# A change to a kernel

A Trainium2 kernel in raw Bass. Each change is traced through the code before it is run; then its result is given, and at the end why.

## The inputs

From the reference program:

~~~python
kernel_name = 'mk_adaln_d2_jaxref_r8_912b45'
~~~

The reference program's inputs, by name, type and shape:

~~~text
L0_attn_x: float32 [2, 2048, 128]
L0_attn_Wq: float32 [128, 128]
L0_attn_Wk: float32 [128, 128]
L0_attn_Wv: float32 [128, 128]
L0_ffn_w_gate: float32 [352, 128]
L0_ffn_w_up: float32 [352, 128]
L0_ffn_w_down: float32 [128, 352]
L0_c: float32 [2, 128]
L0_wmod: float32 [128, 768]
L1_attn_qk: float32 [128, 128]
L1_attn_ov: float32 [128, 128]
L1_ffn_gate_w: float32 [8, 128]
L1_ffn_lb_bias: float32 [8]
L1_ffn_expert_gate_w: float32 [8, 64, 128]
L1_ffn_expert_up_w: float32 [8, 64, 128]
L1_ffn_expert_down_w: float32 [8, 128, 64]
L1_ffn_shared_gate_w: float32 [128, 128]
L1_ffn_shared_up_w: float32 [128, 128]
L1_ffn_shared_down_w: float32 [128, 128]
L1_c: float32 [2, 128]
L1_wmod: float32 [128, 768]
~~~

## The kernel

This version passes the check below. Parts that the changes do not touch are left out, as marked.

~~~python
from contextlib import ExitStack
import concourse.bass as bass
import numpy as np
from concourse import mybir
P = 128
BATCH, SEQ, D = 2, 2048, 128
TILES = SEQ // P
GROUP = 4
GROUPS = TILES // GROUP
BANK = 512
INNER = 352
BLOCK = 16
EXPERTS, EI, SI = 8, 64, 128
PAIRS = EXPERTS // 2
UNITS = PAIRS + 1
K_TILES = -(-INNER // P)
K_SIZE = [min(P, INNER - k * P) for k in range(K_TILES)]
LN_EPS = 1e-5
BIG = 1e30
ROUND = 1.5 * 2.0 ** 22
TIES_DOWN = 1.0 - 2.0 ** -22
EXPONENT = 0x7F800000
# ... lines 23 to 25 left out
AX = mybir.AxisListType
F32, BF16, I32 = mybir.dt.float32, mybir.dt.bfloat16, mybir.dt.int32
# ... lines 28 to 53 left out
FFN_LAG, DOWN_LAG = 6, 8
# ... lines 55 to 99 left out
def build(nc, x, cos, sin, wq, wk, wv, w_gate, w_up, w_down, c0, wmod0, qk, ov, gate_w, lb_bias,
          e_gate, e_up, e_down, s_gate, s_up, s_down, c1, wmod1, out):
    ctx = ExitStack()
    with ctx:
        def sb(name, shape, dt=F32):
            return ctx.enter_context(nc.sbuf_tensor(name, shape, dt))
        def sem(name):
            return ctx.enter_context(nc.semaphore(name))
# ... lines 108 to 110 left out
        RAW = ["c", "wq", "wk", "wv", "gate_w"]
        raw = sb("raw", [P, len(RAW), P])
        RAW_AT = {name: n for n, name in enumerate(RAW)}
# ... lines 114 to 118 left out
        wv_s = sb("wv_s", [P, BATCH, P])
        FP4_W = 2 * K_TILES * P + INNER
        FP4_BLOCKS = FP4_W // BLOCK
        fp4_s = sb("fp4_s", [P, 3, FP4_BLOCKS])
        ov_raw = sb("ov_raw", [P, P])
        wqT, wqrT, wkT, wkrT = (sb(n, [P, P]) for n in ("wqT", "wqrT", "wkT", "wkrT"))
        wv_g = sb("wv_g", [P, BATCH, P])
        qk_sb = sb("qk_sb", [P, P])
        ov_g = sb("ov_g", [P, BATCH, P])
        w_guT = sb("w_guT", [P, 2 * INNER])
        w_dg = sb("w_dg", [P, BATCH, K_TILES, P])
        router_T = sb("router_T", [P, EXPERTS])
        lb_row = sb("lb_row", [P, EXPERTS])
        silu_c = sb("silu_c", [P, 2 * BATCH])
        mod_row = sb("mod_row", [P, BATCH, 2, P])
        ga1_row = sb("ga1_row", [P, BATCH, P])
        COLUMNS = ((0, 0), (0, 1), (1, 0), (1, 1), (1, 3), (1, 4), (1, 5), (0, 2), (0, 5))
        GB1, GA0, GB0 = 6, 7, 8
        mod_col = sb("mod_col", [P, BATCH, len(COLUMNS)])
        ident = sb("ident", [P, P])
        ident_b = sb("ident_b", [P, P], BF16)
        ones = sb("ones", [P, P])
# ... lines 141 to 151 left out
        tick = sb("tick", [P, 1])
# ... lines 153 to 155 left out
        mod_next = sb("mod_next", [P, len(COLUMNS)])
        mod_now = sb("mod_now", [P, len(COLUMNS)])
        hT = sb("hT", [P, SEQ])
        hT_all = sb("hT_all", [P, BATCH * SEQ])
        fp4_raw, fp4_abs = hT_all[:, 0:FP4_W], hT_all[:, FP4_W:2 * FP4_W]
        q_parts, k_parts, h_parts = ([sb(f"{n}_high", [P, SEQ], F32R), sb(f"{n}_low", [P, SEQ], F32R)]
                                     for n in ("q", "k", "h"))
        rope_t = sb("rope_t", [P, 4, BANK])
# ... lines 164 to 171 stand in the diff
        row_max = sb("row_max", [P, 2, GROUP])
        neg_max = sb("neg_max", [P, 2])
        rsum = sb("rsum", [P, 2])
        xq = sb("xq", [P, GROUP * P])
        qa = sb("qa", [P, BANK])
        qp = sb("qp", [P, BANK])
        ha = sb("ha", [P, INNER])
        hp = sb("hp", [P, INNER])
# ... lines 180 to 196 left out
        MOE_DEPTH = 4
        moe_s, moe_y = (probs[:, 0, n * 2 * BANK:(n + 1) * 2 * BANK].rearrange("p (k n) -> p k n", n=BANK)
                        for n in range(2))
        moe_h = probs[:, 1, :].rearrange("p (k n) -> p k n", n=BANK)
        moe_h_parts = [t[:].rearrange("p (k n) -> p k n", n=BANK) for t in k_parts]
        moe_in = q_parts[0][:].rearrange("p (k part n) -> p k part n", part=2, n=BANK)
        moe_w = [t[:, 0:3 * UNITS * P] for t in h_parts]
        DOWN_AT = 2 * UNITS * P
        ps = ctx.enter_context(nc.psum_tensor("ps", [P, 8 * BANK], F32))
# ... lines 206 to 215 stand in the diff
        x_first_loaded = sem("x_first_loaded")
        rope_first_loaded = sem("rope_first_loaded")
        fp4_w_loaded = sem("fp4_w_loaded")
# ... lines 219 to 222 left out
        consts = sem("consts")
        zeroed = sem("zeroed")
        setup_act = sem("setup_act")
        setup_dve = sem("setup_dve")
# ... lines 227 to 232 stand in the diff
        xn0_ready = sem("xn0_ready")
        proj_ready = sem("proj_ready")
        v_proj_ready = sem("v_proj_ready")
        roped = sem("roped")
        q_ready = sem("q_ready")
# ... lines 238 to 247 left out
        copied = sem("copied")
# ... lines 249 to 293 left out
        fp4_at = {"g": 0, "u": K_TILES * P, "d": 2 * K_TILES * P}
        def fp4_rows(name):
# ... lines 296 to 321 stand in the diff
                sp.dma_start(fp4_raw[:, at:at + whole * P].rearrange("p (k h) -> p k h", h=P),
                             w[0:whole * P, :].rearrange("(k p) h -> p k h", p=P)).then_inc(fp4_w_loaded, 16)
                sp.dma_start(fp4_raw[0:INNER - whole * P, at + whole * P:at + (whole + 1) * P],
# ... lines 325 to 335 stand in the diff
                for g in range(EDGE_TILE // GROUP, GROUPS):
                    sp.wait_ge(v_ready, b * 2 * GROUPS + g + 1)
                    if b and g == EDGE_TILE // GROUP:
                        sp.wait_ge(x_attn, (b - 1) * SLOTS + TILES)
                    done = b * (GROUPS - EDGE_TILE // GROUP) + g - EDGE_TILE // GROUP
                    if done:
                        sp.wait_ge(v_edge_loaded, 16 * done)
                    tiles = slice(g * GROUP - EDGE_TILE, (g + 1) * GROUP - EDGE_TILE)
                    sp.dma_start(v_edge[P - 1:P, tiles, :], v_sb[0:1, g * GROUP:(g + 1) * GROUP, :]).then_inc(v_edge_loaded, 16)
            EDGES = BATCH * (GROUPS - EDGE_TILE // GROUP)
            sp.wait_ge(v_edge_loaded, 16 * EDGES)
            sp.wait_ge(x_attn, (BATCH - 1) * SLOTS + TILES)
            for n, (shared, pairs) in enumerate(((s_gate, e_gate), (s_up, e_up), (s_down, e_down))):
# ... lines 349 to 353 left out
                else:
                    sp.dma_start(moe_raw[:, at + 1:at + UNITS, :].rearrange("h q (a i) -> h (q a) i", a=2),
                                 pairs.rearrange("e h i -> h e i")).then_inc(moe_w_loaded, 16)
            for b in range(BATCH):
                for g in range(GROUPS):
                    sp.wait_ge(out_ready, b * GROUPS + g + 1)
                    sp.dma_start(out_view[:, bass.ds(b * TILES + g * GROUP, GROUP), :],
                                 x_sb[:, bass.ds(b * TILES + g * GROUP, GROUP), :]).then_inc(out_stored, 16)
            sp.wait_ge(out_stored, 16 * BATCH * GROUPS)
# ... lines 363 to 368 stand in the diff
                pool.memset(fp4_raw[K_SIZE[-1]:P, at:at + P], 0.0).then_inc(zeroed, 1)
            pool.wait_ge(zeroed, 3)
            pool.memset(mask0[:], 0.0).then_inc(zeroed, 1)
            pool.memset(mask1[:], 0.0).then_inc(zeroed, 1)
            pool.memset(half[:], -0.5).then_inc(zeroed, 1)
            pool.memset(ones[:], 1.0).then_inc(zeroed, 1)
            pool.memset(v_sb[:, :, P:V_W], 1.0).then_inc(zeroed, 1)
            pool.memset(unpick[:], 0.0).then_inc(zeroed, 1)
# ... lines 377 to 384 stand in the diff
                               pattern=[[-1, P]], channel_multiplier=1).then_inc(consts, 1)
            uv = unpick[:].rearrange("p q (a i) -> p q a i", a=2)
            pool.affine_select(out=uv, in_=uv, compare_op=ALU.not_equal, fill=-BIG, base=0,
                               pattern=[[-2, PAIRS], [-1, 2], [0, EI]], channel_multiplier=1).then_inc(consts, 1)
            pool.wait_ge(consts, 4)
            pool.tensor_copy(ident_b[:], ident[:]).then_inc(consts, 1)
# ... lines 391 to 393 left out
            def scale_and_shift(kinds, n):
                rows = slice(0, kinds)
# ... lines 396 to 398 left out
                pool.tensor_scalar(minus_mean[:, rows, :], mv[:, rows, :, 0], -1.0, None, ALU.mult)
                pool.tensor_tensor(rstd[:, rows, :], veps[:, rows, :], half[:, rows, :], ALU.pow).then_inc(rstd_ready[0], 1)
                pool.wait_ge(rstd_ready[0], n)
                pool.tensor_tensor(shift[:, rows, :], minus_mean[:, rows, :], rstd[:, rows, :],
                                   ALU.mult).then_inc(shift_ready, 1)
# ... lines 404 to 415 stand in the diff
                    first = b * TILES + g * GROUP
                    def add_shift(t):
                        pool.wait_ge(h_scaled, first + t + 1)
                        pool.tensor_tensor(tiles[t], tiles[t], mod_row_now[:, 0, :], ALU.add).then_inc(h_shifted, 1)
                    for t in range(GROUP):
                        pool.wait_ge(xn1_ready, first + t + 1)
                        pool.tensor_tensor(tiles[t], tiles[t], mod_row_now[:, 1, :], ALU.mult).then_inc(h_scaled, 1)
# ... lines 423 to 468 left out
                for s in range(SLOTS):
# ... lines 470 to 487 left out
                        scale_and_shift(1 + (at(NORM2_SLOT) is not None), b * 2 * GROUPS + s // GROUP + 1)
                    if at(NORM2_SLOT + 2) is not None:
# ... lines 490 to 515 stand in the diff
                mm.then_inc(turned, 1)
# ... lines 517 to 550 stand in the diff
                start, width = score_chunks(layer, i)[c]
                last = c == len(score_chunks(layer, i)) - 1
                full = width // P * P
                tile = slice(i * P, (i + 1) * P)
                def products(cols, stop):
                    passes = ((0, 0), (0, 1), (1, 0))
                    for n, (q, k) in enumerate(passes):
                        mm = pe.matmul(ps[:, cols], q_parts[q][:, tile], keys[k][:, cols],
                                       start=(n == 0), stop=(stop and n == len(passes) - 1))
                    return mm
                beyond = 2 if width > full else 0
                within = beyond if full < BANK and edge_by_vector(layer, i) else 0
                mm = products(slice(start, start + full + within), not last)
                if last:
                    mm = pe.matmul(ps[:, start + full - P:start + full + within], ident_b[:],
                                   (mask0, mask1)[layer][:, 0:P + within], start=False, stop=True)
                    if beyond > within:
                        alone = slice(start + full, start + full + 2)
                        products(alone, False)
                        mm = pe.matmul(ps[:, alone], ident_b[:], mask0[:, P:P + 2], start=False, stop=True)
                mm.then_inc(scores_ready, 1)
            def project_v_of(batch, g, weights):
                for t in range(GROUP):
                    mm = pe.matmul(bank(UP, t * P, (t + 1) * P), hT[:, (g * GROUP + t) * P:(g * GROUP + t + 1) * P],
                                   weights[:, bass.ds(batch, 1), :].rearrange("p a n -> p (a n)"),
                                   start=True, stop=True)
                mm.then_inc(v_proj_ready, 1)
            def first_values_and_scores(b, batch):
                pe.wait_ge(roped, (b + 1) * 4 * GROUPS + 4)
# ... lines 580 to 587 stand in the diff
                def out_of_bank(key):
                    pe.wait_ge(copied, TURN_AT[b, *key] + 1)
                def turn_group(key):
                    kind, g = key
                    if kind in ("fp4_first", "fp4_rest"):
# ... lines 593 to 595 left out
                        for t in range(*FP4_PARTS[part]):
                            mm = pe.transpose(bank(TURN, t * P, (t + 1) * P), xq[:, t * P:(t + 1) * P], ident[:])
                        mm.then_inc(turned, 1)
# ... lines 599 to 659 left out
                def values(s, c):
# ... lines 661 to 667 left out
                    for k, (j, size) in enumerate(chunks[c]):
                        n = TURNS_BEFORE[layer, i] + c
                        mm = pe.matmul(bank(OUT_AT, 0, V_W), probsT[0:size, n % 4, k * P:(k + 1) * P],
                                       v_sb[0:size, j, :], start=(c == 0 and k == 0),
                                       stop=(c == len(chunks) - 1 and k == len(chunks[c]) - 1))
                    mm.then_inc(pv_done, 1)
                def gate_up(n):
                    g, t = divmod(n, GROUP)
                    if t < 2:
# ... lines 677 to 682 stand in the diff
                    if early_group(s, K0_SLOT) is not None:
                        pe.wait_ge(roped, b * 4 * GROUPS + 4 * early_group(s, K0_SLOT) + 2)
                    if early_group(s, Q0_SLOT) is not None:
                        pe.wait_ge(roped, b * 4 * GROUPS + 4 * early_group(s, Q0_SLOT) + 4)
                    if early_group(s, V0_SLOT) is not None:
                        pe.wait_ge(v_ready, b * 2 * GROUPS + early_group(s, V0_SLOT) + 1)
                    if group_at(n + FFN_LAG, Q1_SLOT) is not None:
                        pe.wait_ge(q_ready, b * Q_READY + 2 * GROUPS + group_at(n + FFN_LAG, Q1_SLOT) + 1)
# ... lines 691 to 694 left out
                def turn_hq(n):
                    pe.wait_ge(hq_ready, b * TILES + n + 1)
                    bank_free(("hq", n))
                    for k, size in enumerate(K_SIZE):
                        mm = pe.transpose(bank(TURN, k * P, (k + 1) * P, size),
                                          hq[:, n % 2, k * P:k * P + size], ident[:])
# ... lines 701 to 712 stand in the diff
                        return
                    pe.wait_ge(gu_used, b * TILES + min(s - FFN_LAG, TILES))
                    if g is not None:
                        pe.matmul(bank(GATE), qk_sb[:], hT[:, g * BANK:(g + 1) * BANK],
# ... lines 717 to 721 left out
                def logits(g):
# ... lines 723 to 725 left out
                    if b + 1 < BATCH and g >= GROUPS - 2:
                        pe.wait_ge(roped, (b + 1) * 4 * GROUPS + 4)
                    if g < 3:
                        pe.wait_ge(v_ready, b * 2 * GROUPS + GROUPS + min(g + 3, GROUPS))
                    for t in range(GROUP):
                        mm = pe.matmul(bank(UP, t * EXPERTS, (t + 1) * EXPERTS), hT_group[:, t * P:(t + 1) * P],
                                       router_T[:], start=True, stop=True)
                    mm.then_inc(logits_ready, 1)
                for s in range(SLOTS):
                    following = len(score_chunks(*divmod(s + 1, TILES))) if s + 1 < SLOTS else 0
# ... lines 736 to 741 stand in the diff
                    project_1(s)
                    for c in range(max(n, following - 1)):
# ... lines 744 to 753 left out
                        if 1 <= c < n:
# ... lines 755 to 760 stand in the diff
                    first_values_and_scores(b, b + 1)
                keep_clock(GATE, 11 if b + 1 < BATCH else 18)
                turn_group(("norm3", GROUPS - 1))
                keep_clock(GATE, 4)
# ... lines 765 to 769 left out
            pe.wait_ge(copied, ALL_TURNS + 1)
            for n in range(3 * UNITS):
                mm = pe.transpose(bank(4 + n // GROUP, n % GROUP * P, (n % GROUP + 1) * P), moe_raw[:, n, :], ident[:])
# ... lines 773 to 833 left out
        @block.scalar
# ... lines 835 to 868 stand in the diff
                act.wait_ge(v_proj_ready, n + 1)
                act.activation(v_sb[:, g * GROUP:(g + 1) * GROUP, 0:P],
                               bank(UP).rearrange("p (t d) -> p t d", d=P), ACT.Copy).then_inc(v_ready, 1)
            def first_exp(b):
                start, width = score_chunks(0, 0)[0]
                act.wait_ge(max_ready, (b + 1) * SLOTS + 1)
                act.activation(probs[:, 0, start:start + width], ps[:, start:start + width], ACT.Exp,
# ... lines 876 to 878 left out
            for b in range(BATCH):
# ... lines 880 to 946 left out
                def copy_probs(s, c):
# ... lines 948 to 954 left out
                    ins = None
                    if full:
                        ins = act.activation(probsT[:, n % 4, 0:full], bank(TURN, 0, full), ACT.Copy)
                    if chunk[-1][1] == 1:
                        ins = act.activation(probsT[0:1, n % 4, full:full + P], bank(TURN, full, full + P, 1),
                                             ACT.Copy)
                    ins.then_inc(copied, 1)
                def round_rope(g, which):
                    act.wait_ge(rope_summed, b * ROPE_SUMS + 2 * (g - 1) + which + 1)
                    act.activation((k_parts, q_parts)[which][0][:, g * BANK:(g + 1) * BANK], rope_t[:, 2 * which, :],
# ... lines 965 to 972 stand in the diff
                    if early_group(s, Q0_SLOT + 1) is not None:
                        round_rope(early_group(s, Q0_SLOT + 1), 1)
                for s in range(SLOTS):
# ... lines 976 to 986 left out
                    for c in range(max(n, turns)):
# ... lines 988 to 993 left out
                        if c + 2 < n:
# ... lines 995 to 1000 stand in the diff
                        normalise_2(group_at(s, NORM2_SLOT + 1))
# ... lines 1002 to 1006 left out
                act.wait_ge(copied, TURN_AT[b, "norm3", GROUPS - 1] + 1)
# ... lines 1008 to 1010 left out
            act.activation(moe_w[0][:, 0:DOWN_AT + P], ps[:, 4 * BANK:4 * BANK + DOWN_AT + P],
                           ACT.Copy).then_inc(moe_w_ready, 1)
# ... lines 1013 to 1016 left out
            for b in range(BATCH):
# ... lines 1018 to 1032 left out
                for n in range(N):
# ... lines 1034 to 1038 left out
                    act.activation(moe_h_parts[0][:, n % MOE_DEPTH, :], moe_h[:, n % MOE_DEPTH, :],
                                   ACT.Copy).then_inc(moe_h_high, 1)
# ... lines 1041 to 1044 left out
        def _(dve):
            steps = [0]
            def link(ins):
# ... lines 1048 to 1061 stand in the diff
                link(dve.scalar_tensor_tensor(out=low, in0=src, scalar=0.0, in1=low, op0=ALU.is_lt, op1=ALU.mult))
                link(dve.tensor_tensor(dst, up, low, ALU.add))
            def send_statistics(kind, kinds, link):
                for n in range(kind, kind + kinds):
                    for k in range(GROUP):
                        ins = dve.bn_aggr(mv[:, n, k, :], bn[:, n, k, :])
                link(ins)
                rows = slice(kind, kind + kinds)
                dve.tensor_scalar(veps[:, rows, :], mv[:, rows, :, 1], LN_EPS, None, ALU.add).then_inc(var_ready[kind // 2], 1)
            def first_tile(batch, t):
                return x_sb[:, bass.ds(batch * TILES + t, 1), :].rearrange("p t d -> p (t d)")
            def first_statistics(batch, g, link):
                for t in range(GROUP):
                    ins = dve.bn_stats(bn[:, 2, t, :], first_tile(batch, g * GROUP + t))
                link(ins)
                send_statistics(2, 1, link)
            def first_normalise(b, batch, g):
                dve.wait_ge(rstd_ready[1], (b + 1) * GROUPS + g + 1)
                for t in range(GROUP):
# ... lines 1081 to 1142 stand in the diff
                def statistics(kind, t):
                    return dve.bn_stats(bn[:, kind, t % GROUP, :], x_tile(t))
                def normalise(kind, n, g):
                    dve.wait_ge(rstd_ready[kind // 2], b * NORM_GROUPS[kind] + n + 1)
                    for t in range(GROUP):
                        ins = dve.tensor_scalar(xn[:, g, t * P:(t + 1) * P], x_tile(g * GROUP + t), mv[:, kind, t, 0:1],
                                                rstd[:, kind, t:t + 1], ALU.subtract, ALU.mult)
                    return ins
                def normalise_in_slot(s):
                    at = lambda first: group_at(s, first + 1)
                    if early_group(s, NORM0_SLOT + 1) is not None:
                        normalise(2, early_group(s, NORM0_SLOT + 1), early_group(s, NORM0_SLOT + 1)).then_inc(xn0_ready, 1)
# ... lines 1155 to 1261 left out
                for s in range(SLOTS):
# ... lines 1263 to 1278 left out
                    if b + 1 < BATCH and s in (NEXT_SLOT - 1, NEXT_SLOT + 1):
                        first_normalise(b, BATCH - 1 - b, int(s > NEXT_SLOT))
                    if ffn_tile(s, FFN_LAG) is not None:
                        quantise_h(s - FFN_LAG)
                    if early_group(s, NORM0_SLOT) is not None:
                        norm_0_statistics(early_group(s, NORM0_SLOT))
# ... lines 1285 to 1290 stand in the diff
                        take_logits(group_at(s, LOGIT_SLOT))
                normalise_in_slot(SLOTS + 1)
# ... lines 1293 to 1295 left out
            def over_experts(t):
                return t.unsqueeze(2).to_broadcast([P, ALL, EXPERTS])
# ... lines 1298 to 1392 left out
    scale = np.float32(D ** -0.25)
# ... lines 1394 to 1411 left out
~~~

## The check

Each version is built for the chip and then run in the instruction-level simulator with its race detector on. The run must end, and the outputs must be finite and agree with the reference within bounds. A version can fail by a data race, a semaphore race, a deadlock, NaN or inf, wrong values, a read of memory that it has not written, or a refusal by the build. The simulator fills memory that was never written with NaN and refuses most reads of bytes that still belong to an earlier tile.

## Change 1, to the kernel above

~~~diff
--- before.py
+++ after.py
@@ -164,8 +164,8 @@
         v_sb = sb("v_sb", [P, TILES, V_W])
         probs = sb("probs", [P, 2, SEQ])
         probsT = sb("probsT", [P, 4, BANK])
-        fp4_q = probs[:, 0, 0:FP4_W]
-        fp4_d = probs[:, 1, 0:BATCH * INNER].rearrange("p (b n) -> p b n", b=BATCH)
+        fp4_q = probs[:, 0, SEQ - FP4_W:SEQ]
+        fp4_d = probs[:, 1, SEQ - BATCH * INNER:SEQ].rearrange("p (b n) -> p b n", b=BATCH)
         silu_cb = probsT[:, 0, :].rearrange("p (n d) -> p n d", d=P)
         wmod_sb = hT_all[:, 2 * FP4_W:2 * FP4_W + 12 * P].rearrange("p (l n) -> p l n", l=2)
         up_t, low_t = hT[:, 2 * BANK:3 * BANK], hT[:, 3 * BANK:4 * BANK]
@@ -206,10 +206,16 @@
         def bank(n, a=0, b=BANK, rows=P):
             return ps[0:rows, n * BANK + a:n * BANK + b]
         TURN, OUT_AT, GATE, UP = 4, 5, 6, 7
+        FIRST_Q_BANKS = (1, 2)
         DOWN = slice(2 * P, 3 * P)
         SUMS = bank(7, 3 * P, 3 * P + 2 * EXPERTS)
         x_loaded = sem("x_loaded")
         c_loaded = sem("c_loaded")
+        wmod_first_loaded = sem("wmod_first_loaded")
+        wmod_loaded = sem("wmod_loaded")
+        wv_loaded = sem("wv_loaded")
+        x_second_loaded = sem("x_second_loaded")
+        x_rest_loaded = sem("x_rest_loaded")
         attn_w_loaded = sem("attn_w_loaded")
         layer1_w_loaded = sem("layer1_w_loaded")
         rope_loaded = sem("rope_loaded")
@@ -227,6 +233,9 @@
         fp4_scaled = sem("fp4_scaled")
         fp4_rounded = sem("fp4_rounded")
         fp4_gated = sem("fp4_gated")
+        fp4_turned = sem("fp4_turned")
+        fp4_ready = sem("fp4_ready")
+        mod_set = sem("mod_set")
         setup_pe = sem("setup_pe")
         dve_step = sem("dve_step")
         xn_ready = sem("xn_ready")
@@ -296,26 +305,25 @@
             return [fp4_q[0:rows, fp4_at[name] + k * P:fp4_at[name] + (k + 1) * P] for k, rows in enumerate(K_SIZE)]
         blocks = lambda t: t.rearrange("p (k e) -> p k e", e=BLOCK)
         fp4_wide = lambda k: fp4_s[:, k, :].unsqueeze(2).to_broadcast([P, FP4_BLOCKS, BLOCK])
-        SETUP_T = [[raw[:, RAW_AT["wq"], :], raw[:, RAW_AT["wk"], :], raw[0:EXPERTS, RAW_AT["gate_w"], :]],
-                   [wv_s[:, b, :] for b in range(BATCH)],
-                   fp4_rows("g"), fp4_rows("u")] + \
+        FP4_T = [fp4_rows("g"), fp4_rows("u")] + \
             [[fp4_d[:, b, k * P:k * P + rows] for k, rows in enumerate(K_SIZE)] for b in range(BATCH)]
+        FP4_BANK = (2, 2, 3, 3)
+        FP4_ROUND_AT = {1: "g", 2: "u", 4: "d"}
+        FP4_TURN_AT = {3: 0, 5: 1, 6: 2, 7: 3}
         block = ctx.enter_context(nc.Block())
         @block.sync
         def _(sp):
             for l, c in enumerate((c0, c1)):
                 sp.dma_start(raw[2 * l:2 * l + 2, RAW_AT["c"], :], c).then_inc(c_loaded, 16)
-            for l, w in enumerate((wmod0, wmod1)):
-                sp.dma_start(wmod_sb[:, l, :], w).then_inc(c_loaded, 16)
-            for name, w in (("wq", wq), ("wk", wk), ("wv", wv)):
-                sp.dma_start(raw[:, RAW_AT[name], :], w).then_inc(attn_w_loaded, 16)
-            sp.dma_start(raw[0:EXPERTS, RAW_AT["gate_w"], :], gate_w).then_inc(attn_w_loaded, 16)
             def load_x(b, t, n, loaded):
                 sp.dma_start(x_sb[:, b * TILES + t:b * TILES + t + n, :], x_view[:, b, t:t + n]).then_inc(loaded, 16)
             def load_rope(a, z, loaded):
                 sp.dma_start(rope_cos[:, a:z], cos[:, a:z]).then_inc(loaded, 16)
                 sp.dma_start(rope_sin[:, a:z], sin[:, a:z]).then_inc(loaded, 16)
-            load_x(0, 0, TILES // 2, x_first_loaded)
+            sp.dma_start(wmod_sb[:, 0, 0:2 * P], wmod0[:, 0:2 * P]).then_inc(wmod_first_loaded, 16)
+            load_x(0, 0, GROUP, x_first_loaded)
+            for name, w in (("wq", wq), ("wk", wk)):
+                sp.dma_start(raw[:, RAW_AT[name], :], w).then_inc(attn_w_loaded, 16)
             whole = INNER // P
             for name, w in (("g", w_gate), ("u", w_up)):
                 at = fp4_at[name]
@@ -325,11 +333,16 @@
                              w[whole * P:, :]).then_inc(fp4_w_loaded, 16)
             sp.dma_start(fp4_raw[:, fp4_at["d"]:], w_down).then_inc(fp4_w_loaded, 16)
             load_rope(0, BANK, rope_first_loaded)
-            load_x(0, TILES // 2, TILES // 2, x_loaded)
+            load_x(0, GROUP, GROUP, x_second_loaded)
+            sp.dma_start(wmod_sb[:, 0, 2 * P:], wmod0[:, 2 * P:]).then_inc(wmod_loaded, 16)
+            sp.dma_start(wmod_sb[:, 1, :], wmod1).then_inc(wmod_loaded, 16)
+            sp.dma_start(raw[:, RAW_AT["wv"], :], wv).then_inc(wv_loaded, 16)
+            sp.dma_start(raw[0:EXPERTS, RAW_AT["gate_w"], :], gate_w).then_inc(wv_loaded, 16)
+            load_rope(BANK, SEQ, rope_loaded)
+            load_x(0, TILES // 2, TILES // 2, x_rest_loaded)
             sp.dma_start(qk_sb[:], qk).then_inc(layer1_w_loaded, 16)
             sp.dma_start(ov_raw[:], ov).then_inc(layer1_w_loaded, 16)
             sp.dma_start(lb_row[:], lb_bias.partition_broadcast(P)).then_inc(layer1_w_loaded, 16)
-            load_rope(BANK, SEQ, rope_loaded)
             load_x(1, 0, TILES, x_loaded)
             sp.wait_ge(edge_zeroed, 1)
             for b in range(BATCH):
@@ -363,6 +376,10 @@
         @block.gpsimd
         def _(pool):
             pool.memset(ident[:], 0.0).then_inc(zeroed, 1)
+            pool.wait_ge(zeroed, 1)
+            pool.affine_select(out=ident[:], in_=ident[:], compare_op=ALU.not_equal, fill=1.0, base=0,
+                               pattern=[[-1, P]], channel_multiplier=1).then_inc(consts, 1)
+            pool.wait_ge(consts, 1)
             for name in ("g", "u"):
                 at = fp4_at[name] + (K_TILES - 1) * P
                 pool.wait_ge(zeroed, 1 + (name == "u"))
@@ -377,8 +394,6 @@
             pool.iota(priority[:], pattern=[[-1, EXPERTS]], base=EXPERTS, channel_multiplier=0,
                       allow_small_or_imprecise_dtypes=True).then_inc(zeroed, 1)
             pool.wait_ge(zeroed, 10)
-            pool.affine_select(out=ident[:], in_=ident[:], compare_op=ALU.not_equal, fill=1.0, base=0,
-                               pattern=[[-1, P]], channel_multiplier=1).then_inc(consts, 1)
             pool.affine_select(out=mask0[:], in_=mask0[:], compare_op=ALU.is_ge, fill=-BIG, base=1,
                                pattern=[[-1, P + 2]], channel_multiplier=1).then_inc(consts, 1)
             pool.affine_select(out=mask1[:], in_=mask1[:], compare_op=ALU.is_ge, fill=-BIG, base=0,
@@ -404,12 +419,18 @@
             first_rsqrt(1)
             first_rsqrt(2)
             pool.memset(v_edge[:], 0.0).then_inc(edge_zeroed, 1)
-            pool.wait_ge(fp4_scaled, 1)
-            pool.tensor_tensor(fp4_q, fp4_q, fp4_abs, ALU.add).then_inc(fp4_rounded, 1)
-            pool.wait_ge(fp4_rounded, 1)
-            pool.tensor_tensor(fp4_q, fp4_q, fp4_abs, ALU.subtract).then_inc(fp4_rounded, 1)
-            pool.wait_ge(fp4_rounded, 2)
-            pool.tensor_tensor(blocks(fp4_q), blocks(fp4_q), fp4_wide(1), ALU.mult).then_inc(fp4_rounded, 1)
+            def fp4_round(name):
+                n = "gud".index(name)
+                a = fp4_at[name]
+                z = a + (INNER if name == "d" else K_TILES * P)
+                q, m = fp4_q[:, a:z], fp4_abs[:, a:z]
+                scales = fp4_s[:, 1, a // BLOCK:z // BLOCK].unsqueeze(2).to_broadcast([P, (z - a) // BLOCK, BLOCK])
+                pool.wait_ge(fp4_scaled, 1)
+                pool.tensor_tensor(q, q, m, ALU.add).then_inc(fp4_rounded, 1)
+                pool.wait_ge(fp4_rounded, 3 * n + 1)
+                pool.tensor_tensor(q, q, m, ALU.subtract).then_inc(fp4_rounded, 1)
+                pool.wait_ge(fp4_rounded, 3 * n + 2)
+                pool.tensor_tensor(blocks(q), blocks(q), scales, ALU.mult).then_inc(fp4_rounded, 1)
             for b in range(BATCH):
                 def modulate_1(g):
                     tiles = [xn[:, g, t * P:(t + 1) * P] for t in range(GROUP)]
@@ -490,26 +511,12 @@
                         keys_low(at(NORM2_SLOT + 2))
                     if at(FP4_SLOT) is not None:
                         xq_scaled(at(FP4_SLOT))
+                    if b == 0 and s in FP4_ROUND_AT:
+                        fp4_round(FP4_ROUND_AT[s])
             pool.wait_ge(logits_ready, BATCH * GROUPS)
             pool.memset(unsel, 0.0).then_inc(unsel_zeroed, 1)
         @block.tensor
         def _(pe):
-            pe.wait_ge(consts, 5)
-            pe.wait_ge(c_loaded, 64)
-            pe.transpose(bank(TURN, 0, 2 * BATCH), raw[0:2 * BATCH, RAW_AT["c"], :],
-                         ident[0:2 * BATCH, 0:2 * BATCH]).then_inc(setup_pe, 1)
-            pe.wait_ge(setup_act, 1)
-            for n, (l, chunk) in enumerate(COLUMNS):
-                mm = pe.matmul(bank(3, 2 * n, 2 * n + 2), wmod_sb[:, l, chunk * P:(chunk + 1) * P],
-                               silu_c[:, 2 * l:2 * l + 2], start=True, stop=True)
-            mm.then_inc(setup_pe, 1)
-            pe.wait_ge(setup_dve, 1)
-            for b in range(BATCH):
-                pe.matmul(bank(b, 0, 2 * P), silu_cb[:, b, :], wmod_sb[:, 0, 3 * P:5 * P], start=True, stop=True)
-            for b in range(BATCH):
-                mm = pe.matmul(bank(2, b * P, (b + 1) * P), silu_cb[:, 2 + b, :], wmod_sb[:, 1, 2 * P:3 * P],
-                               start=True, stop=True)
-            mm.then_inc(setup_pe, 1)
             def turn_normed(g):
                 for t in range(GROUP):
                     mm = pe.transpose(bank(TURN, t * P, (t + 1) * P), xn[:, g, t * P:(t + 1) * P], ident[:])
@@ -517,34 +524,9 @@
             def keep_clock(free_bank, times):
                 for _ in range(times):
                     pe.matmul(bank(free_bank), ident_b[:], unpick[:].rearrange("p q n -> p (q n)"), start=True, stop=True)
-            def project_0(g, which):
-                for dst, w in zip((GATE, UP), ((wkT, wkrT), (wqT, wqrT))[which]):
+            def project_0(g, which, banks=(GATE, UP)):
+                for dst, w in zip(banks, ((wkT, wkrT), (wqT, wqrT))[which]):
                     pe.matmul(bank(dst), w[:], hT[:, g * BANK:(g + 1) * BANK], start=True, stop=True).then_inc(proj_ready, 1)
-            pe.wait_ge(attn_w_loaded, 16 * 4)
-            for n, group in enumerate(SETUP_T):
-                if n == 2:
-                    pe.wait_ge(xn0_ready, 1)
-                    pe.wait_ge(setup_act, 2)
-                    turn_normed(0)
-                    pe.wait_ge(copied, 1)
-                    project_0(0, 0)
-                    keep_clock(3, 46)
-                    pe.wait_ge(roped, 2)
-                    project_0(0, 1)
-                    pe.wait_ge(roped, 4)
-                if n == 1:
-                    pe.wait_ge(setup_dve, 2)
-                if n == 2:
-                    pe.wait_ge(fp4_rounded, 3)
-                if n == 4:
-                    pe.wait_ge(fp4_gated, BATCH)
-                if n >= GROUP:
-                    pe.wait_ge(setup_act, n - GROUP + 2)
-                for k, src in enumerate(group):
-                    mm = pe.transpose(bank(TURN + n % GROUP, k * P, k * P + src.shape[0], src.shape[1]), src,
-                                      ident[0:src.shape[0], 0:src.shape[0]])
-                mm.then_inc(setup_pe, 1)
-            pe.wait_ge(setup_act, 1 + len(SETUP_T))
             def score_products(s, c):
                 layer, i = divmod(s, TILES)
                 keys = (k_parts, h_parts)[layer]
@@ -580,8 +562,50 @@
                 project_v_of(batch, 0, wv_g)
                 pe.wait_ge(q_ready, (b + 1) * Q_READY + 2)
                 score_products(0, 0)
-            pe.wait_ge(setup_dve, 3)
-            first_values_and_scores(-1, 0)
+            def mod_columns(numbers):
+                for n in numbers:
+                    l, chunk = COLUMNS[n]
+                    mm = pe.matmul(bank(3, 2 * n, 2 * n + 2), wmod_sb[:, l, chunk * P:(chunk + 1) * P],
+                                   silu_c[:, 2 * l:2 * l + 2], start=True, stop=True)
+                mm.then_inc(setup_pe, 1)
+            pe.wait_ge(consts, 1)
+            pe.wait_ge(c_loaded, 32)
+            pe.transpose(bank(TURN, 0, 2 * BATCH), raw[0:2 * BATCH, RAW_AT["c"], :],
+                         ident[0:2 * BATCH, 0:2 * BATCH]).then_inc(setup_pe, 1)
+            pe.wait_ge(attn_w_loaded, 32)
+            pe.transpose(bank(OUT_AT, 0, P), raw[:, RAW_AT["wq"], :], ident[:])
+            pe.transpose(bank(OUT_AT, P, 2 * P), raw[:, RAW_AT["wk"], :], ident[:]).then_inc(setup_pe, 1)
+            pe.wait_ge(setup_act, 1)
+            pe.wait_ge(wmod_first_loaded, 16)
+            mod_columns((0, 1))
+            pe.wait_ge(consts, 5)
+            keep_clock(0, 8)
+            pe.wait_ge(xn0_ready, 1)
+            pe.wait_ge(setup_act, 2)
+            turn_normed(0)
+            pe.wait_ge(copied, 1)
+            project_0(0, 0)
+            project_0(0, 1, FIRST_Q_BANKS)
+            pe.wait_ge(wmod_loaded, 32)
+            mod_columns(range(2, len(COLUMNS)))
+            keep_clock(0, 12)
+            pe.wait_ge(q_ready, 2)
+            score_products(0, 0)
+            pe.wait_ge(setup_dve, 2)
+            pe.wait_ge(wv_loaded, 32)
+            for b in range(BATCH):
+                pe.transpose(bank(OUT_AT, b * P, (b + 1) * P), wv_s[:, b, :], ident[:])
+            pe.transpose(bank(OUT_AT, 2 * P, 2 * P + EXPERTS), raw[0:EXPERTS, RAW_AT["gate_w"], :],
+                         ident[0:EXPERTS, 0:EXPERTS]).then_inc(setup_pe, 1)
+            pe.wait_ge(roped, 4)
+            for b in range(BATCH):
+                pe.matmul(bank(1, b * 2 * P, (b + 1) * 2 * P), silu_cb[:, b, :], wmod_sb[:, 0, 3 * P:5 * P], start=True, stop=True)
+            for b in range(BATCH):
+                mm = pe.matmul(bank(2, b * P, (b + 1) * P), silu_cb[:, 2 + b, :], wmod_sb[:, 1, 2 * P:3 * P],
+                               start=True, stop=True)
+            mm.then_inc(setup_pe, 1)
+            pe.wait_ge(setup_act, 3)
+            project_v_of(0, 0, wv_g)
             for b in range(BATCH):
                 def bank_free(key):
                     pe.wait_ge(copied, TURN_AT[b, *key])
@@ -677,6 +701,8 @@
                         out_of_bank((("fp4_first", "fp4_rest")[t], g))
                     if n >= 1:
                         pe.wait_ge(gu_used, b * TILES + n)
+                    if b == 0 and n == 0:
+                        pe.wait_ge(fp4_ready, 2)
                     if v1_group(n + FFN_LAG) is not None:
                         pe.wait_ge(v_ready, b * 2 * GROUPS + GROUPS + v1_group(n + FFN_LAG) + 1)
                     s = n + FFN_LAG
@@ -701,12 +727,25 @@
                     mm.then_inc(turned, 1)
                 def down(n):
                     out_of_bank(("hq", n))
+                    if b == 0 and n == 0:
+                        pe.wait_ge(fp4_ready, 4)
                     outputs_read(n + DOWN_LAG)
                     for k, size in enumerate(K_SIZE):
                         mm = pe.matmul(bank(OUT_AT, DOWN.start, DOWN.stop), hqT[0:size, k * P:(k + 1) * P],
                                        w_dg[0:size, bass.ds(b, 1), k, :].rearrange("p a n -> p (a n)"),
                                        start=(k == 0), stop=(k == K_TILES - 1))
                     mm.then_inc(down_ready, 1)
+                def turn_fp4(n):
+                    if n < BATCH:
+                        pe.wait_ge(fp4_rounded, 3 * (n + 1))
+                    else:
+                        pe.wait_ge(fp4_gated, n - BATCH + 1)
+                    if n % 2:
+                        pe.wait_ge(fp4_ready, n)
+                    for k, src in enumerate(FP4_T[n]):
+                        mm = pe.transpose(bank(FP4_BANK[n], k * P, k * P + src.shape[0], src.shape[1]), src,
+                                          ident[0:src.shape[0], 0:src.shape[0]])
+                    mm.then_inc(fp4_turned, 1)
                 def project_1(s):
                     g, v = group_at(s, Q1_SLOT), v1_group(s)
                     if g is None and v is None:
@@ -736,6 +775,8 @@
                     n = len(turn_chunks(*divmod(s, TILES)))
                     for key in input_turns(b, s):
                         turn_group(key)
+                    if b == 0 and s == GROUP - 1:
+                        pe.wait_ge(setup_dve, 3)
                     if following:
                         scores(s + 1, 0)
                     project_0_in(s)
@@ -755,6 +796,8 @@
                             values(s, c - 1)
                     if group_at(s, LOGIT_SLOT) is not None:
                         logits(group_at(s, LOGIT_SLOT))
+                    if b == 0 and s in FP4_TURN_AT:
+                        turn_fp4(FP4_TURN_AT[s])
                     values(s, n - 1)
                 pe.wait_ge(logits_sum, b * GROUPS + GROUPS - 1)
                 if b + 1 < BATCH:
@@ -835,34 +878,36 @@
         def _(act):
             act.wait_ge(setup_pe, 1)
             act.activation(silu_c[:], bank(TURN, 0, 2 * BATCH), ACT.Silu).then_inc(setup_act, 1)
-            def turned_group(n):
-                act.wait_ge(setup_pe, n + 4)
-                return bank(TURN + n % GROUP)
-            src = turned_group(0)
+            act.wait_ge(setup_pe, 2)
             for n, (plain, rot) in enumerate(((wqT, wqrT), (wkT, wkrT))):
-                cols = src[:, n * P:(n + 1) * P]
+                cols = bank(OUT_AT, n * P, (n + 1) * P)
                 act.activation(plain[:], cols, ACT.Copy)
                 from_pairs, to_pairs = (t.rearrange("p (i two) -> p i two", two=2) for t in (cols, rot[:]))
                 act.activation(to_pairs[:, :, 0], from_pairs[:, :, 1], ACT.Copy, scale=-1.0)
-                act.activation(to_pairs[:, :, 1], from_pairs[:, :, 0], ACT.Copy)
-            act.activation(router_T[:], src[:, 2 * P:2 * P + EXPERTS], ACT.Copy).then_inc(setup_act, 1)
-            act.activation(wv_g[:].rearrange("p b n -> p (b n)"), turned_group(1)[:, 0:BATCH * P],
-                           ACT.Copy).then_inc(setup_act, 1)
+                ins = act.activation(to_pairs[:, :, 1], from_pairs[:, :, 0], ACT.Copy)
+            ins.then_inc(setup_act, 1)
             act.wait_ge(turned, 1)
             act.activation(hT[:, 0:BANK], bank(TURN), ACT.Identity, scale=mod_col[:, 0, 1:2],
                            bias=mod_col[:, 0, 0:1]).then_inc(copied, 1)
-            act.wait_ge(fp4_rounded, 3)
-            for b in range(BATCH):
-                act.activation(fp4_d[:, b, :], fp4_q[:, fp4_at["d"]:], ACT.Copy,
-                               scale=mod_col[:, b, GB0:GB0 + 1]).then_inc(fp4_gated, 1)
-            for n in range(2):
-                act.activation(w_guT[:, n * INNER:(n + 1) * INNER], turned_group(2 + n)[:, 0:INNER],
-                               ACT.Copy).then_inc(setup_act, 1)
-            for b in range(BATCH):
-                src = turned_group(4 + b).rearrange("p (k n) -> p k n", n=P)
-                act.activation(w_dg[:, b, 0:K_TILES - 1, :], src[:, 0:K_TILES - 1, :], ACT.Copy)
-                act.activation(w_dg[0:K_SIZE[-1], b, K_TILES - 1, :], src[0:K_SIZE[-1], K_TILES - 1, :],
-                               ACT.Copy).then_inc(setup_act, 1)
+            act.wait_ge(setup_pe, 5)
+            act.activation(router_T[:], bank(OUT_AT, 2 * P, 2 * P + EXPERTS), ACT.Copy)
+            act.activation(wv_g[:].rearrange("p b n -> p (b n)"), bank(OUT_AT, 0, BATCH * P),
+                           ACT.Copy).then_inc(setup_act, 1)
+            def copy_fp4(n):
+                act.wait_ge(fp4_turned, n + 1)
+                src = bank(FP4_BANK[n])
+                if n < 2:
+                    act.activation(w_guT[:, n * INNER:(n + 1) * INNER], src[:, 0:INNER], ACT.Copy).then_inc(fp4_ready, 1)
+                    return
+                src = src.rearrange("p (k n) -> p k n", n=P)
+                act.activation(w_dg[:, n - 2, 0:K_TILES - 1, :], src[:, 0:K_TILES - 1, :], ACT.Copy)
+                act.activation(w_dg[0:K_SIZE[-1], n - 2, K_TILES - 1, :], src[0:K_SIZE[-1], K_TILES - 1, :],
+                               ACT.Copy).then_inc(fp4_ready, 1)
+            def gate_fp4():
+                act.wait_ge(fp4_rounded, 9)
+                for b in range(BATCH):
+                    act.activation(fp4_d[:, b, :], fp4_q[:, fp4_at["d"]:], ACT.Copy,
+                                   scale=mod_col[:, b, GB0:GB0 + 1]).then_inc(fp4_gated, 1)
             def put_v_at(g, n):
                 if n % (2 * GROUPS) >= GROUPS:
                     act.wait_ge(v_edge_loaded, 16 * (GROUPS - EDGE_TILE // GROUP) * (n // (2 * GROUPS) + 1))
@@ -965,8 +1010,8 @@
                                    ACT.Copy).then_inc(rope_high, 1)
                 act.activation(mod_now[:], mod_col[:, bass.ds(b, 1), :].rearrange("p a n -> p (a n)"), ACT.Copy)
                 act.activation(mod_next[:], mod_col[:, bass.ds(BATCH - 1 - b, 1), :].rearrange("p a n -> p (a n)"),
-                               ACT.Copy).then_inc(setup_act, 1)
-                act.wait_ge(setup_act, b + 1 + 1 + len(SETUP_T))
+                               ACT.Copy).then_inc(mod_set, 1)
+                act.wait_ge(mod_set, b + 1)
                 def round_ropes(s):
                     if early_group(s, K0_SLOT + 1) is not None:
                         round_rope(early_group(s, K0_SLOT + 1), 0)
@@ -995,6 +1040,10 @@
                             exp(s, c + 2)
                         if c == min(1, turns - 1) and group_at(s, NORM1_SLOT + 1) is not None:
                             normalise_1(group_at(s, NORM1_SLOT + 1))
+                    if b == 0 and s in FP4_TURN_AT:
+                        copy_fp4(FP4_TURN_AT[s])
+                        if FP4_TURN_AT[s] == 1:
+                            gate_fp4()
                     if s >= FP4_SLOT:
                         round_ropes(s)
                     if group_at(s, NORM2_SLOT + 1) is not None:
@@ -1048,14 +1097,9 @@
                 steps[0] += 1
                 ins.then_inc(dve_step, 1)
                 dve.wait_ge(dve_step, steps[0])
-            dve.wait_ge(setup_act, 1)
-            dve.wait_ge(zeroed, 10)
-            for n in range(2 * BATCH):
-                last = dve.tensor_scalar(silu_cb[:, n, :], ones[:], silu_c[:, n:n + 1], None, ALU.mult)
-            last.then_inc(setup_dve, 1)
-            def at_least_quarter(dst, src, shape):
+            def at_least_quarter(dst, src, shape, scratch):
                 w = src.shape[-1] * src.shape[-2]
-                up, low = (t[:, 0:w].rearrange(shape, b=BATCH) for t in (up_t, low_t))
+                up, low = (t[:, 0:w].rearrange(shape, b=BATCH) for t in scratch)
                 link(dve.tensor_scalar(up, src, 0.25, None, ALU.max))
                 link(dve.tensor_scalar(low, src, -0.25, None, ALU.min))
                 link(dve.scalar_tensor_tensor(out=up, in0=src, scalar=0.0, in1=up, op0=ALU.is_ge, op1=ALU.mult))
@@ -1081,62 +1125,72 @@
                     ins = dve.tensor_scalar(xn[:, g, t * P:(t + 1) * P], first_tile(batch, g * GROUP + t), mv[:, 2, t, 0:1],
                                             rstd[:, 2, t:t + 1], ALU.subtract, ALU.mult)
                 ins.then_inc(xn0_ready, 1)
-            def first_rotate(b, which, link):
+            def first_rotate(b, which, link, banks=(GATE, UP)):
                 high, low = (t[:, 0:BANK] for t in (k_parts, q_parts)[which])
                 total = rope_t[:, 2 * which, :]
                 for n in range(2):
                     dve.wait_ge(proj_ready, (b + 1) * 5 * GROUPS + 2 * which + n + 1)
-                    dve.tensor_tensor(rope_t[:, 2 * which + n, :], bank((GATE, UP)[n]),
+                    dve.tensor_tensor(rope_t[:, 2 * which + n, :], bank(banks[n]),
                                       (rope_cos, rope_sin)[n][:, 0:BANK], ALU.mult).then_inc(roped, 1)
                 dve.wait_ge(roped, (b + 1) * 4 * GROUPS + 2 * which + 2)
                 link(dve.tensor_tensor(total, total, rope_t[:, 2 * which + 1, :], ALU.add))
                 link(dve.tensor_copy(high, total))
                 dve.tensor_tensor(low, total, high.bitcast(F32), ALU.subtract).then_inc(q_ready, 1)
-            dve.wait_ge(x_first_loaded, 16)
-            first_statistics(0, 0, link)
-            dve.wait_ge(setup_pe, 2)
-            cols = bank(3, 0, 2 * len(COLUMNS)).rearrange("p (n b) -> p b n", b=BATCH)
-            link(dve.tensor_copy(mod_col[:, :, 0:GB1], cols[:, :, 0:GB1]))
-            for n in (1, 3, 5):
-                link(dve.tensor_scalar(mod_col[:, :, n:n + 1], cols[:, :, n:n + 1], 1.0, None, ALU.add))
-            at_least_quarter(mod_col[:, :, GB1:GB0 + 1], cols[:, :, GB1:GB0 + 1], "p (b n) -> p b n")
-            dve.wait_ge(attn_w_loaded, 16 * 4)
-            for b in range(BATCH):
-                last = dve.tensor_scalar(wv_s[:, b, :], raw[:, RAW_AT["wv"], :], mod_col[:, b, GA0:GA0 + 1], None,
-                                         ALU.mult)
-            last.then_inc(setup_dve, 1)
-            first_normalise(-1, 0, 0)
-            dve.wait_ge(xn0_ready, 1)
-            first_statistics(0, 1, link)
-            dve.wait_ge(fp4_w_loaded, 16 * 5)
-            link(dve.tensor_reduce(fp4_s[:, 0, :], blocks(fp4_raw), AX.X, ALU.max, apply_absolute_value=True))
-            link(dve.tensor_scalar(fp4_s[:, 1, :], fp4_s[:, 0, :], 1.0 / 6.0, 1e-12, ALU.mult, ALU.max))
-            link(dve.reciprocal(fp4_s[:, 2, :], fp4_s[:, 1, :]))
-            link(dve.scalar_tensor_tensor(out=blocks(fp4_q), in0=blocks(fp4_raw), scalar=TIES_DOWN, in1=fp4_wide(2),
-                                          op0=ALU.mult, op1=ALU.mult))
-            link(dve.tensor_scalar(fp4_abs.bitcast(I32), fp4_q.bitcast(I32), EXPONENT, None, ALU.bitwise_and))
-            dve.tensor_scalar(fp4_abs, fp4_abs, 1.0, ROUND, ALU.max, ALU.mult).then_inc(fp4_scaled, 1)
-            first_normalise(-1, 0, 1)
-            dve.wait_ge(rope_first_loaded, 32)
-            first_rotate(-1, 0, link)
-            first_rotate(-1, 1, link)
-            dve.wait_ge(setup_pe, 3)
-            rows = ps[:, 0:BATCH * BANK].rearrange("p (b n) -> p b n", b=BATCH)
-            dve.tensor_copy(mod_row[:, :, 0, :], rows[:, :, 0:P])
-            dve.tensor_scalar(mod_row[:, :, 1, :], rows[:, :, P:2 * P], 1.0, None, ALU.add)
-            link(dve.tensor_copy(ga1_row[:], bank(2, 0, BATCH * P).rearrange("p (b n) -> p b n", b=BATCH)))
-            dve.tensor_copy(tick[:], ones[:, 0:1]).then_inc(setup_dve, 1)
-            at_least_quarter(ga1_row[:], ga1_row[:], "p (b n) -> p b n")
-            dve.wait_ge(layer1_w_loaded, 48)
-            link(dve.tensor_tensor(ov_g[:], ov_raw[:].unsqueeze(1).to_broadcast([P, BATCH, P]), ga1_row[:], ALU.mult))
-            dve.wait_ge(rope_loaded, 32)
-            dve.wait_ge(x_loaded, 32)
             def first_maximum(b):
                 start, width = score_chunks(0, 0)[0]
                 dve.wait_ge(scores_ready, (b + 1) * SCORES + 1)
                 dve.tensor_reduce(neg_max[:, 0:1], ps[:, start:start + width], AX.X, ALU.max,
                                   negate=True).then_inc(max_ready, 1)
+            dve.wait_ge(x_first_loaded, 16)
+            first_statistics(0, 0, link)
+            dve.wait_ge(zeroed, 10)
+            dve.wait_ge(fp4_w_loaded, 16 * 5)
+            link(dve.tensor_reduce(fp4_s[:, 0, :], blocks(fp4_raw), AX.X, ALU.max, apply_absolute_value=True))
+            dve.wait_ge(setup_pe, 3)
+            cols = bank(3, 0, 2 * len(COLUMNS)).rearrange("p (n b) -> p b n", b=BATCH)
+            link(dve.tensor_copy(mod_col[:, :, 0:1], cols[:, :, 0:1]))
+            link(dve.tensor_scalar(mod_col[:, :, 1:2], cols[:, :, 1:2], 1.0, None, ALU.add))
+            first_normalise(-1, 0, 0)
+            link(dve.tensor_scalar(fp4_s[:, 1, :], fp4_s[:, 0, :], 1.0 / 6.0, 1e-12, ALU.mult, ALU.max))
+            link(dve.reciprocal(fp4_s[:, 2, :], fp4_s[:, 1, :]))
+            link(dve.scalar_tensor_tensor(out=blocks(fp4_q), in0=blocks(fp4_raw), scalar=TIES_DOWN, in1=fp4_wide(2),
+                                          op0=ALU.mult, op1=ALU.mult))
+            dve.wait_ge(xn0_ready, 1)
+            dve.wait_ge(x_second_loaded, 16)
+            first_statistics(0, 1, link)
+            dve.wait_ge(rope_first_loaded, 32)
+            first_rotate(-1, 0, link)
+            first_rotate(-1, 1, link, FIRST_Q_BANKS)
+            dve.wait_ge(setup_pe, 4)
+            link(dve.tensor_copy(mod_col[:, :, 2:GB1], cols[:, :, 2:GB1]))
+            for n in (3, 5):
+                link(dve.tensor_scalar(mod_col[:, :, n:n + 1], cols[:, :, n:n + 1], 1.0, None, ALU.add))
+            at_least_quarter(mod_col[:, :, GB1:GB0 + 1], cols[:, :, GB1:GB0 + 1], "p (b n) -> p b n", (up_t, low_t))
+            for n in range(2 * BATCH):
+                last = dve.tensor_scalar(silu_cb[:, n, :], ones[:], silu_c[:, n:n + 1], None, ALU.mult)
+            last.then_inc(setup_dve, 1)
+            dve.wait_ge(wv_loaded, 16 * 2)
+            for b in range(BATCH):
+                last = dve.tensor_scalar(wv_s[:, b, :], raw[:, RAW_AT["wv"], :], mod_col[:, b, GA0:GA0 + 1], None,
+                                         ALU.mult)
+            last.then_inc(setup_dve, 1)
             first_maximum(-1)
+            first_normalise(-1, 0, 1)
+            link(dve.tensor_scalar(fp4_abs.bitcast(I32), fp4_q.bitcast(I32), EXPONENT, None, ALU.bitwise_and))
+            dve.tensor_scalar(fp4_abs, fp4_abs, 1.0, ROUND, ALU.max, ALU.mult).then_inc(fp4_scaled, 1)
+            dve.wait_ge(setup_pe, 6)
+            rows = bank(1).rearrange("p (b n) -> p b n", b=BATCH)
+            dve.tensor_copy(mod_row[:, :, 0, :], rows[:, :, 0:P])
+            dve.tensor_scalar(mod_row[:, :, 1, :], rows[:, :, P:2 * P], 1.0, None, ALU.add)
+            link(dve.tensor_copy(ga1_row[:], bank(2, 0, BATCH * P).rearrange("p (b n) -> p b n", b=BATCH)))
+            dve.tensor_copy(tick[:], ones[:, 0:1]).then_inc(setup_dve, 1)
+            dve.wait_ge(rope_loaded, 32)
+            dve.wait_ge(x_rest_loaded, 16)
+            def layer1_gate():
+                at_least_quarter(ga1_row[:], ga1_row[:], "p (b n) -> p b n", (qa, qp))
+                dve.wait_ge(layer1_w_loaded, 48)
+                link(dve.tensor_tensor(ov_g[:], ov_raw[:].unsqueeze(1).to_broadcast([P, BATCH, P]), ga1_row[:], ALU.mult))
+                dve.wait_ge(x_loaded, 16)
             for b in range(BATCH):
                 def x_tile(t, n=1):
                     return x_sb[:, bass.ds(b * TILES + t, n), :].rearrange("p t d -> p (t d)")
@@ -1285,6 +1339,8 @@
                     if b + 1 < BATCH and s in (NEXT_SLOT - 2, NEXT_SLOT):
                         first_statistics(BATCH - 1 - b, int(s == NEXT_SLOT), link)
                     finish(s)
+                    if b == 0 and s == 2:
+                        layer1_gate()
                     if group_at(s, FP4_SLOT) is not None:
                         fp4_input(group_at(s, FP4_SLOT))
                     if group_at(s, LOGIT_SLOT) is not None:
~~~

### Trace

1. Hunks in order.
- `fp4_q`, `fp4_d` move to the ends of `probs[:, 0]` and `probs[:, 1]`.
- `FIRST_Q_BANKS = (1, 2)`; new semaphores `wmod_first_loaded`, `wmod_loaded`, `wv_loaded`, `x_second_loaded`, `x_rest_loaded`, `fp4_turned`, `fp4_ready`, `mod_set`.
- `SETUP_T` becomes `FP4_T`, banks (2,2,3,3), rounds at slots 1,2,4, turns at slots 3,5,6,7.
- Sync: loads split and reordered.
- Pool: the `ident` select moves up; rounding becomes `fp4_round` in the slot loop.
- PE: setup rewritten; waits on `fp4_ready` and `setup_dve` 3; `turn_fp4`.
- ACT: setup rewritten; `copy_fp4`, `gate_fp4`; `mod_set`.
- DVE: setup reordered; `layer1_gate` at slot 2 with scratch `qa`, `qp`.

2. DMA counts. `c_loaded` 2 DMAs, wait 32. `attn_w_loaded` 2, wait 32. `wmod_loaded` 2, wait 32. `wv_loaded` 2, wait 32. `x_loaded` now 1, wait 16. `fp4_w_loaded` 5, wait 80. x tiles 0-3, 4-7, 8-15 each have a semaphore and a DVE wait. Every wait is the full count.

3. Setup counts. `setup_pe`: c transpose 1, wq/wk 2, `mod_columns((0, 1))` 3, remaining columns 4, wv/gate 5, rows 6. `setup_act`: Silu 1, weight copies 2, `wv_g` 3. `setup_dve`: `silu_cb` 1, `wv_s` 2, tick 3. Each has one producing engine and the waits match. `consts`: `ident` gives 1, `pool.wait_ge(consts, 1)` closes it before the mask selects; total 5 as before.

4. Does the first `hT` activation see `mod_col[:, 0, 0:2]`? DVE links both writes, then `first_normalise` raises `xn0_ready`; PE waits for it, raises `turned`, ACT waits `turned` 1. Closed. Bank 3 is rewritten by the second `mod_columns` after PE's `xn0_ready` wait, so the linked reads are done.

5. Setup banks. TURN: `pe.wait_ge(setup_act, 1)` precedes `turn_normed(0)`. OUT_AT: ACT's weight copies end at `setup_act` 2, waited for before the wv transposes. Banks 1,2: written by `project_0(0, 1, FIRST_Q_BANKS)`, read by `first_rotate` (`roped` 3,4), rewritten after `pe.wait_ge(roped, 4)`. UP for `project_v_of`: `roped` 2 is covered by the same wait. Bank 0: `keep_clock(0, 12)` then `score_products(0, 0)` with `start=True`; the Trainium skill, "TensorE: Matmul & The Clock Gate", states matmuls complete in program order. DVE reads banks 1,2 up to `setup_dve` 3; PE waits for it at s=3 before `scores(4, 0)`, the first score of width 642 reaching bank 1. Closed by that line.

6. `silu_cb` aliases `probsT[:, 0]`. PE's row matmuls read it (`setup_pe` 6). ACT's first `copy_probs` follows a `turned` from a later PE instruction, which completes after them. `wmod_sb` and `fp4_raw`/`fp4_abs` sit in `hT_all` columns 0 to 3776; the later writers of `hT_all` are left out.

7. `up_t`, `low_t` are `hT[:, 1024:1536]` and `hT[:, 1536:2048]`. The setup call is linked and precedes any later `xn0_ready`; the second call has moved to `qa`, `qp` (w = 256 of 512), linked, before `fp4_input` on DVE. Whether Pool or ACT touch `qa`/`qp` by slot 2 is left out.

8. Aliases in `probs`. FP4_W = 768 + 352 = 1120, so `fp4_q` is columns 928-2047: g 928-1311, u 1312-1695, d 1696-2047. `fp4_d` is 1344-2047 of buffer 1. The exp lines of the loop are left out; `first_exp` writes `probs[:, 0, start:start + width]`, and a slot i spans at most (i+1)·128+2 columns. With alternating buffers: s=6 reaches at most 898, below 928; s=8 reaches at most 1154 (g, turned at s=3); s=10 reaches at most 1410 (u, turned at s=5); s=14 reaches d. Buffer 1: s=9 reaches at most 1282, s=11 reaches at most 1538, after the turns at s=6,7. ACT's waits on `fp4_turned` 1..4 at its slots 3,5,6,7 precede those exps. `gate_fp4` reads d on ACT at s=5; PE's waits on `fp4_gated` and ACT's later `fp4_turned` wait cover it.

9. Banks 2,3 in the loop. Scores reach bank 2 at column 1024: s=7 has `start + full` = 1024, `beyond` = 2, so `alone` = 1024:1026 lies in bank 2, issued by PE during slot 6 as `scores(7, c)`. Bank 2 then holds the turned u from slot 5 until `copy_fp4(1)` finishes (`fp4_ready` 2). What orders PE's write after that copy?
- In slot 6, `turn_fp4(2)` waits `fp4_gated` 1; `gate_fp4` runs on ACT behind `copy_fp4(1)`. That wait would cover it, but it stands after the chunk loop.
- `gate_up(0)` has `pe.wait_ge(fp4_ready, 2)`; with FFN_LAG = 6 it runs in slot 6. Its place in the chunk loop is left out.
- `scores(7, 0)` covers bank 0; the chunk with column 1024 is the last of slot 7's chunks, either c=1 or c=2. n for s=6 is about 2 (width 898), so c=1 is issued in the loop. PE also waits on `copied` for slot 6 turns, raised by ACT's slot-6 copies, which follow `copy_fp4(1)` in ACT's FIFO. Whether such a wait or `gate_up(0)` precedes the last score chunk is in the omitted lines 744-753.
This remains a possible bank conflict, not shown.

10. First turn into bank 2 at s=3: DVE's read of `ga1_row` from bank 2 is linked before `setup_dve` 3, waited for earlier in slot 3. `turn_fp4(1)` waits `fp4_ready` 1. Bank 3: `turn_fp4(2)` at s=6 follows DVE's `cols` reads (before `setup_dve` 1); `turn_fp4(3)` waits `fp4_ready` 3. Scores reach bank 3 at s=11 (1536:1538), long after `down(0)` waits `fp4_ready` 4 at slot 8.

11. `fp4_rounded`: g 1-3 (s=1), u 4-6 (s=2), d 7-9 (s=4); waits 3n+1, 3n+2 with n = 0,1,2 give 1,2; 4,5; 7,8. The add for u is issued without waiting for increment 3. Could `wait_ge(fp4_rounded, 4)` be met differently? All increments come from Pool in order and value 4 needs both, so no. PE waits 3, 6; ACT waits 9. The g block includes zeroed rows, covered by DVE's `zeroed` 10 wait.

12. Deadlock. ACT waits `setup_pe` 5, needing `setup_dve` 2 and `q_ready` 2; DVE needs `setup_pe` 4, which needs `copied` 1, raised earlier on ACT. `first_normalise(-1, 0, 1)` needs Pool's `first_rsqrt(2)`, fed by `first_statistics(0, 1)`. No cycle. In the loop, PE slot 3 waits for Pool slot 1, PE slot 5 for Pool slot 2, ACT slot 5 for Pool slot 4: each producer runs a slot or more earlier. `gate_up(0)` at slot 6 needs ACT slot 5; `down(0)` at slot 8 needs ACT slot 7.

13. `pool.wait_ge(zeroed, 1 + (name == "u"))` is unchanged. `router_T` carries no increment of its own but precedes the `wv_g` copy on ACT; OUT_AT is rewritten only after `setup_act` 3. The removed `setup_act` wait for `mod_now` is replaced by `mod_set` b+1.

14. Weighing. No fault is certain from the printed lines. The riskiest new access is PE's write to columns 1024:1026 in slot 6 against `copy_fp4(1)`; the lines that can close it are `pe.wait_ge(fp4_ready, 2)` in `gate_up(0)` and the slot-6 `copied` waits. A data race there is possible; a pass is forecast.

Verdict before the run: it passes the check (chance of passing: 60 in 100).

### Result

The version passed the check. It also gave the right result on a Trainium2 chip.

## Why change 1 passed

A near version failed with a data race:

~~~text
RaceCondition: Serialization hazard (Pool instruction with Q7 core 6 writing SBUF partitions 96-111 then Pool instruction with Q7 core 0 writing SBUF partitions 96-111): the earlier instruction is Pool instruction #7 and engine Pool is only synchronized with Pool instructions through #5 when the current instruction issues; two Q7 cores both reading, or both writing, the same 16 SBUF partitions at the same time can corrupt data and hang the Pool engine (seen on trn2 hardware). Make the Pool engine wait for the earlier instruction's completion before it issues the current one.
Earlier instruction:
[cut]
~~~

From that version to this one:

~~~diff
--- before.py
+++ after.py
@@ -380,4 +380,5 @@
             pool.affine_select(out=ident[:], in_=ident[:], compare_op=ALU.not_equal, fill=1.0, base=0,
                                pattern=[[-1, P]], channel_multiplier=1).then_inc(consts, 1)
+            pool.wait_ge(consts, 1)
             for name in ("g", "u"):
                 at = fp4_at[name] + (K_TILES - 1) * P
~~~

The fragile spot is on Pool. The change moves the `ident` `affine_select` up, so it now stands directly before the `fp4_raw[K_SIZE[-1]:P, ...]` memsets. `K_SIZE[-1]` = 352 − 256 = 96, so these write partitions 96-127. The loop's own wait in front of the first memset, `pool.wait_ge(zeroed, 1 + (name == "u"))`, asks for 1, which the `ident` memset already gave. It does not cover the select. `pool.wait_ge(consts, 1)` does.

Without that line the near version fails. The message names the rule: two Q7 cores must not write the same 16 partitions at once, whatever the tensor. It reports core 6 and then core 0 writing partitions 96-111. The pair is cut from the message. It is likely the select on `ident` followed by the memset that starts at partition 96. In the old code that memset followed the `ident` memset under the `zeroed` wait, and the select came after `zeroed` 10.

The Trainium skill, "GPSIMD Engine Reference", states that consecutive Pool instructions are no barrier between cores, and draws from that the hazard of a read of another core's writes. The message speaks of partitions; that the tensors differ is read from the code. No chip run of the near version is shown.

The trace in hindsight. Step 5 calls `scores(4, 0)` the first score to reach bank 1, which contradicts the span that steps 8 to 10 use: by (i+1)·128+2, slot 3 spans 514 columns and its columns 512 and 513 already lie in bank 1. `scores(3, 0)` is issued in slot 2, before the `setup_dve` wait at s=3, so that line does not close it; what orders that write is in left-out lines, and the race detector found no conflict. Step 3 quoted the deciding line, `pool.wait_ge(consts, 1)`, but only as ordering the counts "before the mask selects". It missed that the line keeps the select apart from the memset at partition 96. Step 13 called the `zeroed` wait unchanged and did not look at its new neighbour. Step 14 named the bank 2 write at 1024:1026 as the riskiest access. The race detector found no conflict there, which settles step 9 for the check. Steps 6, 7 and 9 rested on left-out lines. Step 8 guessed alternating `probs` buffers, and step 9 guessed the chunk count.

To carry over. When a Pool instruction is moved so that it neighbours one starting at another partition offset (here 96 against 0) and both write some of the same 16 partitions, check that a wait covering the earlier instruction's completion, or an explicit drain, stands between them, even when the two write different tensors.
